# A change to a kernel

A Trainium2 kernel in raw Bass. Each change is traced through the code before it is run; then its result is given, and at the end why.

## The inputs

The reference program's inputs, by name, type and shape:

~~~text
x: float32 [8, 256, 512]
ctx_2048: float32 [8, 256, 512]
L0_xattn_ssm_kernel: float32 [32, 512]
L0_xattn_D: float32 [32]
L0_ffn_gate_w: float32 [16, 512]
L0_ffn_w_gate: float32 [16, 512, 352]
L0_ffn_w_up: float32 [16, 512, 352]
L0_ffn_w_down: float32 [16, 352, 512]
L0_ffn_sw_gate: float32 [512, 704]
L0_ffn_sw_up: float32 [512, 704]
L0_ffn_sw_down: float32 [704, 512]
~~~

## The kernel

This version passes the check below. Parts that the changes do not touch are left out, as marked.

~~~python
import concourse.bass as bass
from concourse import mybir
from contextlib import ExitStack
fp32 = mybir.dt.float32
fp32r = mybir.dt.float32r
bf16 = mybir.dt.bfloat16
int32 = mybir.dt.int32
ALU = mybir.AluOpType
ACT = mybir.ActivationFunctionType
AX = mybir.AxisListType
P = 128
PASSES = ((0, 0), (0, 1), (1, 0))
def wait(eng, sem, value):
    if not (isinstance(value, int) and value <= 0):
        eng.wait_ge(sem, value)
def xattn_moe_kernel(nc, x, ctx, taps, skip, gate_w, w_gate, w_up, w_down, sw_gate, sw_up, sw_down, out):
    B, ROWS, L = x.shape
    H = taps.shape[0]
    HD = ROWS // H
    E, _, I = w_gate.shape
    IS = sw_gate.shape[1]
    CAP, TOPK, EPS = 256, 4, 1e-5
    T = B * ROWS
    LB = L // P
    GH = 4
    GR = GH * HD
    NG = H // GH
    TR = P // B
    TT = GR // TR
    GT = TT * P
# ... lines 31 to 34 left out
    SJ = -(-IS // P)
    SK = [min(P, IS - j * P) for j in range(SJ)]
    ORDER = [SJ - 1] + list(range(SJ - 1))
    REST = SK[-1]
    UP = IS + E
    EJ = -(-I // P)
    EK = [min(P, I - j * P) for j in range(EJ)]
    HALVES = CAP // P
    NT = NG * TT
    TE = NT * E
# ... lines 45 to 56 left out
    with es:
        def sem(name):
            return es.enter_context(nc.semaphore(name))
# ... lines 60 to 63 left out
        def place(name, shape, dt):
            size = 1
            for n in shape[1:]:
                size *= n
            size = -(-size * (2 if dt == bf16 else 4) // 32) * 32
            t = nc.alloc_sbuf_tensor_at(name, shape, dt, offset=cursor[0])
            cursor[0] += size
            assert cursor[0] <= arena_base + arena_bytes, (name, cursor[0])
            return t
# ... lines 73 to 78 stand in the diff
        colmod_i = place("colmod_i", [P, P], int32)
        row_i = place("row_i", [P, 3], int32)
        row_f = place("row_f", [P, 3], fp32)
        iota_c = place("iota_c", [P, P], bf16)
# ... lines 83 to 88 stand in the diff
        xstat = place("xstat", [P, TT, 6], fp32)
        xmv = place("xmv", [P, TT, 2], fp32)
# ... lines 91 to 101 left out
        sw = place("sw", [P, LB, 2, UP + IS], fp32r)
# ... lines 103 to 105 left out
        sil = place("sil", [P, 2, CAP], fp32)
        mid = place("mid", [P, 2, CAP], fp32)
        stage_at = cursor[0]
        midh = place("midh", [P, SJ, CAP], fp32r)
        midl = place("midl", [P, SJ, CAP], fp32r)
# ... lines 111 to 143 left out
        skip_t = place("skip_t", [H, 1], fp32)
        cursor[0] = xT_at
        gate_rows = place("gate_rows", [E, L], fp32)
        PADW = E + 8
        cursor[0] = spare_at
        scp = place("scp", [P, NT, PADW], fp32)
# ... lines 150 to 167 stand in the diff
        in_half = place("in_half", [P, HALVES, TE], bf16)
        assert cursor[0] <= spare_at
        cursor[0] = spare_end
        ew0 = place("ew0", [P, LB, 2, 2 * I], fp32r)
        ed0 = place("ed0", [P, EJ, 2, L], fp32r)
        raw_w0 = place("raw_w0", [P, LB, 2 * I], fp32)
        raw_d0 = place("raw_d0", [P, EJ, L], fp32)
# ... lines 175 to 180 stand in the diff
        slot_b = place("slot_b", [P, HALVES], fp32)
        slot_rows = place("slot_rows", [P, E, HALVES], int32)
# ... lines 183 to 185 left out
        raw_d = [raw_d0, place("raw_d1", [P, EJ, L], fp32)]
        ew = [ew0, place("ew1", [P, LB, 2, 2 * I], fp32r)]
        assert cursor[0] <= shared_at + LB * 2 * (UP + IS) * 4
        ed = [ed0, place("ed1", [P, EJ, 2, L], fp32r)]
# ... lines 190 to 192 left out
        yb = es.enter_context(nc.psum_tensor("yb", [P, LB, 512], fp32))
        gu = es.enter_context(nc.psum_tensor("gu", [P, 2, 512], fp32))
        mb = es.enter_context(nc.psum_tensor("mb", [P, 2, 512], fp32))
# ... lines 196 to 210 left out
        consts = sem("consts")
# ... lines 212 to 224 left out
        d_mul, d_sum = sem("d_mul"), sem("d_sum")
# ... lines 226 to 228 left out
        lgT_ok, lg_tr, lg_ok = sem("lgT_ok"), sem("lg_tr"), sem("lg_ok")
        gu_mm, sil_ok, mid_ok, mid_h, mid_l = sem("gu_mm"), sem("sil_ok"), sem("mid_ok"), sem("mid_h"), sem("mid_l")
        rest_l = sem("rest_l")
# ... lines 232 to 240 stand in the diff
        e_mm, e_sil, e_mid, e_midh, e_midl = sem("e_mm"), sem("e_sil"), sem("e_mid"), sem("e_midh"), sem("e_midl")
        e_dn, e_ok = sem("e_dn"), sem("e_ok")
# ... lines 243 to 249 stand in the diff
        def low_done(eng, piece):
            if piece in POOL_PIECES:
# ... lines 252 to 258 left out
        def whole(n):
            return isinstance(n, int) and n < GH
        def whole_kv(n):
# ... lines 262 to 267 stand in the diff
        def by_tile(t, tiles):
            return t[:].rearrange("p (e n) -> p n e", n=NT)[:, tiles, :]
        def width(tiles):
            return tiles.stop - tiles.start
# ... lines 272 to 408 left out
        def _(pe):
# ... lines 410 to 446 left out
            def prep_ctx(g):
                pe.wait_ge(ctx_in, 32 * g + 32)
                wait(pe, n_l, TT * (g - 1))
                for t in range(TT):
                    wait(pe, q_ev, TT * (g - 1) + t + 1)
                    transposes(mb[:, t, :], lambda c: c_t[:, t, c * P:(c + 1) * P]).then_inc(c_tr, 1)
            def prep_q(g):
                wait(pe, lg_ok, g - 1)
                for t in range(TT):
                    pe.wait_ge(x_nrm, TT * g + t + 1)
                    pe.wait_ge(k_ev, TT * g + t + 1)
                    transposes(mb[:, t, :], lambda c: xq[:, t, (LB - 1 - c) * P:(LB - c) * P]).then_inc(q_tr, 1)
# ... lines 459 to 464 left out
            def normalised(g):
                for t in range(TT):
                    pe.wait_ge(t_nrm, TT * g + t + 1)
                    pe.wait_ge(x1_ok, TT * g + t + 1)
                    transposes(mb[:, t, :], lambda c: xn[:, t, c * P:(c + 1) * P]).then_inc(n_tr, 1)
            def router_waits(g):
                pe.wait_ge(lgT_ok, g + 1)
                pe.wait_ge(n_l, TT * g + TT)
                if not isinstance(g, int) or g < NG - 1:
                    pe.wait_ge(k_ev, TT * g + TT * 2)
            def router(g):
                at = SK[-1]
                for t in range(TT):
# ... lines 478 to 485 stand in the diff
                    low_done(pe, 3)
                pe.wait_ge(n_h, TT * g + TT)
# ... lines 488 to 513 stand in the diff
                for t in tiles:
                    cols = slice(t * P, (t + 1) * P)
                    if -1 in chunks:
                        pe.matmul(gu[:, t, :], midh[0:2 * REST, SJ - 1, cols], sd[0:2 * REST, SJ - 1, 0, :],
                                  start=True, stop=False)
                        pe.matmul(gu[:, t, :], midh[0:2 * REST, SJ - 1, cols], sd[0:2 * REST, SJ - 1, 1, :],
                                  start=False, stop=False)
                    for j in chunks:
                        if j < 0:
                            continue
# ... lines 524 to 529 stand in the diff
                    if SJ - 2 in chunks:
                        last.then_inc(dn_mm, 1)
# ... lines 532 to 559 left out
            pe.wait_ge(consts, 2)
# ... lines 561 to 582 left out
            normalised(NG - 1)
            down(NG - 2, [1], range(2, SJ - 1))
# ... lines 585 to 601 stand in the diff
                    last = pe.matmul(yb[:, 2, 0:HALVES * 6], onehot[:, t, :],
                                     VH[:, bass.ds(col, 1), :, :].rearrange("p a h c -> p (a h c)"),
                                     start=(t == 0), stop=(t == NT - 1))
                last.then_inc(sl_mm, 1)
# ... lines 606 to 611 stand in the diff
            def expert_gu(e, k, j):
                m = EK[j]
                if j == 0:
                    pe.wait_ge(ew_h, LB * e + LB)
                    pe.wait_ge(ew_l, LB * e + LB)
                    pe.wait_ge(g_h, HALVES * e + HALVES)
# ... lines 618 to 623 stand in the diff
                        for a, b in PASSES:
                            col = u * I + j * P
                            last = pe.matmul(egu[j][0:m, u * CAP:(u + 1) * CAP], ew[k][:, c, a, col:col + m],
                                             xgT[k][:, c, b, :], start=(c == 0 and (a, b) == PASSES[0]),
                                             stop=(c == LB - 1 and (a, b) == PASSES[-1]))
                last.then_inc(e_mm, 1)
            def expert_down(e, k):
                pe.wait_ge(e_midh, EJ * e + EJ)
                pe.wait_ge(e_midl, EJ * e + EJ)
                pe.wait_ge(ed_h, e + 1)
                pe.wait_ge(ed_l, e + 1)
                for h in range(HALVES):
                    wait(pe, e_ok, HALVES * e - HALVES + h + 1)
                    for j in range(EJ):
                        for a, b in PASSES:
                            lhs = (midh, midl)[a]
                            last = pe.matmul(mb[:, h, :], lhs[0:EK[j], EJ * k + j, h * P:(h + 1) * P],
                                             ed[k][0:EK[j], j, b, :], start=(j == 0 and (a, b) == PASSES[0]),
                                             stop=(j == EJ - 1 and (a, b) == PASSES[-1]))
                    last.then_inc(e_dn, 1)
# ... lines 644 to 662 stand in the diff
                if next2:
                    slots(e + 2)
# ... lines 665 to 668 left out
            def last_unit(e, k):
                expert_gu(e, k, 0)
                expert_down(e - 1, 1 - k)
                expert_gu(e, k, 1)
# ... lines 673 to 681 stand in the diff
            unit(0, 0, False, True)
            for e in range(1, E - 2):
# ... lines 684 to 687 left out
        def _(act):
            def split_shared(piece):
                if piece < LB:
# ... lines 691 to 693 left out
                    act.activation(sw[:, piece, 0, UP:UP + IS], raw[:, IS:2 * IS], ACT.Copy).then_inc(sw_h, 1)
# ... lines 695 to 717 left out
            def evacuate(dst, g, arrived, signal, free, free_at):
                for t in range(TT):
# ... lines 720 to 722 left out
                    act.activation(tile, mb[:, t, :].rearrange("p (c w) -> p c w", c=LB), ACT.Copy).then_inc(signal, 1)
            def round_kv(n, s):
                act.wait_ge(kv_m, n)
                if isinstance(n, int) and n == GH + 1:
                    act.wait_ge(conv, n - 2)
# ... lines 728 to 741 stand in the diff
                act.wait_ge(mid_ok, SJ * g + i + 1)
                wait(act, dn_mm, TT * g)
                act.activation(midh[0:m, j, :], mid[0:m, i % 2, :], ACT.Copy).then_inc(mid_h, 1)
            def round_tokens(g):
                for t in range(TT):
                    act.wait_ge(n_tr, TT * g + t + 1)
                    wait(act, gu_mm, SJ * g)
                    act.activation(xT[:, :, 0, t * P:(t + 1) * P], mb[:, t, :].rearrange("p (c k) -> p c k", c=LB),
                                   ACT.Copy).then_inc(n_h, 1)
            def keep_scores(g):
                act.wait_ge(lg_tr, g + 1)
                act.activation(logits[:, bass.ds(g, 1), :].rearrange("p a e -> p (a e)"), mb[:, 1, 0:TT * E],
                               ACT.Copy).then_inc(lg_ok, 1)
            def exponents(i):
                tiles = ROUND[i]
                act.wait_ge(rt, i + 1)
                act.activation(scp[:, tiles, 0:E], rep[:, tiles, 0:E], ACT.Exp).then_inc(rt_exp, 1)
# ... lines 759 to 817 left out
            act.activation(sw[:, :, 0, IS:UP], mb[:, 0, 0:LB * E].rearrange("p (c e) -> p c e", c=LB),
                           ACT.Copy).then_inc(gate_h, 1)
# ... lines 820 to 824 left out
            evacuate(qT, 1, q_tr, q_ev, d_mul, 0)
# ... lines 826 to 829 left out
                steps(g, True, True)
# ... lines 831 to 839 stand in the diff
                act.activation(ew[k][:, c, 0, :], raw_w[k][:, c, :], ACT.Copy).then_inc(ew_h, 1)
            def split_d(e, k):
                act.wait_ge(rawd_in[k], 32 * ((e - k) // 2) + 32 if isinstance(e, int) else e * 16 + (32 - 16 * k))
                wait(act, e_dn, HALVES * e - HALVES)
                act.activation(ed[k][:, 0:2, 0, :], raw_d[k][:, 0:2, :], ACT.Copy)
                act.activation(ed[k][0:EK[2], 2, 0, :], raw_d[k][0:EK[2], 2, :], ACT.Copy).then_inc(ed_h, 1)
            def weigh(e, k):
# ... lines 847 to 850 left out
                for h in range(HALVES):
                    act.wait_ge(e_dn, HALVES * e + h + 1)
                    wait(act, added, 16 * HALVES * (e - 1))
                    act.activation(weighed[k][:, h, :], mb[:, h, :], ACT.Copy, scale=slot_wts[:, e, h:h + 1]).then_inc(e_ok, 1)
            def round_rows(e, k):
                for h in range(HALVES):
                    act.wait_ge(g_tr, HALVES * e + h + 1)
                    wait(act, e_mm, EJ * e - EJ)
                    act.activation(xgT[k][:, :, 0, h * P:(h + 1) * P],
                                   yb[:, h, :].rearrange("p (c n) -> p c n", c=LB), ACT.Copy).then_inc(g_h, 1)
            def e_silu(e, k, j):
                m, s = EK[j], (EJ * k + j) % 2
                act.wait_ge(e_mm, EJ * e + j + 1)
                wait(act, e_mid, EJ * e + j - 1)
                act.activation(sil[0:m, s, :], egu[j][0:m, 0:CAP], ACT.Silu).then_inc(e_sil, 1)
            def e_round(e, k, j):
                m, s = EK[j], (EJ * k + j) % 2
                act.wait_ge(e_mid, EJ * e + j + 1)
                wait(act, e_dn, HALVES * e - HALVES)
                act.activation(midh[0:m, EJ * k + j, :], mid[0:m, s, :], ACT.Copy).then_inc(e_midh, 1)
# ... lines 871 to 884 left out
            def last_unit(e, k):
# ... lines 886 to 890 left out
                for j in range(1, EJ):
# ... lines 892 to 903 stand in the diff
            round_rows(0, 0)
# ... lines 905 to 911 left out
        def _(pool):
            made = [0]
            def const(ins, after=True):
                ins.then_inc(consts, 1)
                made[0] += 1
                pool.wait_ge(consts, made[0])
            pool.memset(pad[:], 0.0).then_inc(pad_ok, 1)
            const(pool.memset(ident[:], 0.0))
            const(pool.affine_select(out=ident[:], in_=ident[:], compare_op=ALU.not_equal, fill=1.0, base=0,
                                     pattern=[[-1, P]], channel_multiplier=1))
            const(pool.memset(half_neg[:], -0.5))
# ... lines 923 to 929 stand in the diff
            def inverse(rs, nb, ve, nm, steps, ready, count, used, signal):
                pool.wait_ge(ready, count)
                wait(pool, used, TT * (count - 1))
                pool.tensor_tensor(rs[:], ve[:], half_neg[:], ALU.pow).then_inc(steps, 1)
                pool.wait_ge(steps, count)
                pool.tensor_tensor(nb[:], nm[:], rs[:], ALU.mult).then_inc(signal, 1)
# ... lines 936 to 963 left out
            def low_mid(g, i):
                j = ORDER[i]
                m = SK[j]
                pool.wait_ge(mid_h, SJ * g + i + 1)
                wait(pool, dn_mm, TT * g)
                pool.tensor_tensor(midl[0:m, j, :], mid[0:m, i % 2, :], midh[0:m, j, :].bitcast(fp32), ALU.subtract)\
                    .then_inc(mid_l, 1)
# ... lines 971 to 1029 left out
            parts = [0]
            def weights(i):
                tiles = ROUND[i]
                w, left = by_tile(wt, tiles), by_tile(wrest, tiles)
                part = lambda c: V[:, :, c:c + 1].rearrange("p (e n) a -> p n (e a)", n=NT)[:, tiles, :]
# ... lines 1035 to 1063 left out
            def scatter(e, k):
# ... lines 1065 to 1067 left out
                for h in range(HALVES):
                    pool.wait_ge(e_ok, HALVES * e + h + 1)
# ... lines 1070 to 1072 left out
                    pool.indirect_dma_start(out_rows, bass.IndirectOffsetOnAxis(slot_rows[:, e, h:h + 1], 0),
                                            weighed[k][:, h, :], None, bounds_check=T - 1, oob_is_err=False,
                                            compute_op=ALU.add).then_inc(added, 16)
            def unit(e, k, before, next2):
                if next2:
                    gather(e + 2, k)
# ... lines 1079 to 1088 stand in the diff
                unit(e, e % 2, True, True)
            unit(E - 2, 0, True, False)
# ... lines 1091 to 1093 left out
        def _(dve):
            links = [0]
            def link(ins):
                links[0] += 1
                ins.then_inc(chain, 1)
                dve.wait_ge(chain, links[0])
# ... lines 1100 to 1132 left out
            def multiply(n, g, hl):
# ... lines 1134 to 1138 left out
                def blocks(lo, hi):
                    for d in range(HD):
                        w = (HD - d) * B
                        pair = yb[:, lo:hi, POFF[d]:POFF[d] + w].rearrange("p c (a u) -> p c a u", u=2)
                        first = q[:, lo:hi, 0:w].rearrange("p c (a u) -> p c a u", u=2)
# ... lines 1144 to 1154 left out
            def add_up(n, g, hl):
                s = hl % 2
                dve.wait_ge(d_mul, n + 1)
# ... lines 1158 to 1161 left out
            def add_x(g):
                if isinstance(g, int) and g == 0:
                    low_done(dve, 2)
                for t in range(TT):
                    dve.wait_ge(o_tr, TT * g + t + 1)
                    wait(dve, dn_ok, TT * (g - 1))
                    dve.tensor_tensor(x1_tile(g, t), mb[:, t, ::-1], x_tile(g, t), ALU.add).then_inc(x1_ok, 1)
# ... lines 1169 to 1172 left out
            def low_tokens(g):
                for t in range(TT):
                    dve.wait_ge(n_h, TT * g + t + 1)
                    wait(dve, gu_mm, SJ * g)
                    cols = slice(t * P, (t + 1) * P)
                    dve.tensor_tensor(xT[:, :, 1, cols], mb[:, t, :].rearrange("p (c n) -> p c n", c=LB),
                                      xT[:, :, 0, cols].bitcast(fp32), ALU.subtract).then_inc(n_l, 1)
            def middle(g, i):
                m = SK[ORDER[i]]
                dve.wait_ge(sil_ok, SJ * g + i + 1)
                wait(dve, mid_h, SJ * g + max(i - 1, 0))
# ... lines 1184 to 1190 stand in the diff
                wait(dve, dn_mm, TT * g)
                dve.tensor_tensor(midh[REST:2 * REST, SJ - 1, :], mid[0:REST, 0, :],
                                  midh[0:REST, SJ - 1, :].bitcast(fp32), ALU.subtract).then_inc(rest_l, 1)
            def low_mid(g, i):
                j = ORDER[i]
                dve.wait_ge(mid_h, SJ * g + i + 1)
                wait(dve, dn_mm, TT * g)
                dve.tensor_tensor(midl[:, j, :], mid[:, i % 2, :], midh[:, j, :].bitcast(fp32), ALU.subtract)\
                    .then_inc(last_l, 1)
            def chunk_sum(g, tiles=range(TT)):
                for t in tiles:
                    dve.wait_ge(dn_mm, TT * g + t + 1)
                    wait(dve, out_out, 16 * TT * g)
                    dve.tensor_tensor(yo[:, t, :], gu[:, t, :], x1_tile(g, t), ALU.add).then_inc(dn_ok, 1)
            def scores(i):
                tiles = ROUND[i]
                dve.wait_ge(lg_ok, tiles.stop // TT)
                src = logits[:].rearrange("p g (t e) -> p (g t) e", e=E)[:, tiles, :]
                link(dve.tensor_reduce(r_max[:, tiles], src, AX.X, ALU.max))
                dve.tensor_tensor(rep[:, tiles, 0:E], src,
                                  r_max[:, tiles].unsqueeze(2).broadcast_to([P, width(tiles), E]),
                                  ALU.subtract).then_inc(rt, 1)
            def start_round_one():
# ... lines 1214 to 1216 left out
                dve.memset(scp[:, :, E:PADW], -1.0)
                dve.memset(reset[:], 1.0)
                scores(0)
            def slot_columns():
                col = lambda c: V[:, :, c:c + 1].rearrange("p c a -> p (c a)")
# ... lines 1222 to 1280 stand in the diff
                if not prep:
                    start_round_one()
# ... lines 1283 to 1295 left out
                for hl in range(1, GH):
# ... lines 1297 to 1300 left out
                    if isinstance(g, int) and g == 0 and hl == 2:
                        dve.wait_ge(gate_h, 1)
                        dve.tensor_tensor(sw[:, :, 1, IS:UP], mb[:, 0, 0:LB * E].rearrange("p (c e) -> p c e", c=LB),
                                          sw[:, :, 0, IS:UP].bitcast(fp32), ALU.subtract).then_inc(gate_l, 1)
                    if post and hl == 1:
                        low_rest(g - 1)
                    if post:
                        middle(g - 1, 2 * hl - 1)
                    if prep and hl == 1:
                        prep_stats(g + 1)
                    for piece in extra[hl:hl + 1]:
# ... lines 1312 to 1318 stand in the diff
            dve.wait_ge(taps_in, 32)
            dve.wait_ge(pad_ok, 1)
            link(dve.tensor_copy(pad[:, 0:L], tap_rows[:, ::-1]))
            dve.tensor_tensor(pad[:, L - 1:L], pad[:, L - 1:L], skip_t[:], ALU.add).then_inc(pad_whole, 1)
            dve.wait_ge(pad_whole, 1)
            link(dve.tensor_copy(padhl[:, 0, :], pad[:]))
            dve.tensor_tensor(padhl[:, 1, :], pad[:], padhl[:, 0, :].bitcast(fp32), ALU.subtract).then_inc(taps_hl, 1)
            prep_stats(0)
            dve.wait_ge(k_ev, TT)
            for d in range(3):
                w = (HD - d) * B
                last = dve.tensor_tensor(kv[:, 0, :, POFF[d]:POFF[d] + w], kT[:, 0, :, 0:w],
                                         kT[:, 0, :, d * B:HD * B], ALU.mult)
            last.then_inc(kv0_m, 1)
            dve.wait_ge(consts, N_CONST)
            dve.tensor_scalar(row_i[:, 1:2], row_i[:, 0:1], B - 1, None, ALU.bitwise_and)
            link(dve.tensor_scalar(row_i[:, 2:3], row_i[:, 0:1], B.bit_length() - 1, None, ALU.logical_shift_right))
            link(dve.tensor_copy(row_f[:], row_i[:]))
# ... lines 1337 to 1343 stand in the diff
            split_shared(2)
            steps(1, True, True, False, (4, 5, None, 6))
            steps(2, True, True, True)
            with dve.Fori(3, NG - 1) as g:
# ... lines 1348 to 1355 stand in the diff
            def one_hot(e):
                wait(dve, sl_mm, e)
                places_e = rank_in[:, bass.ds(e * NT, NT)]
                dve.tensor_tensor(onehot[:], iota_c[:].unsqueeze(1).broadcast_to([P, NT, P]),
                                  places_e.unsqueeze(2).broadcast_to([P, NT, P]), ALU.is_equal).then_inc(oh_ok, 1)
            def decode(e, k):
                dve.wait_ge(sl_mm, e + 1)
                wait(dve, dec[2], e)
                dve.tensor_copy(slot_f[:], yb[:, 2, 0:6 * HALVES].rearrange("p (h c) -> p h c", c=6))\
                    .then_inc(sl_cp, 1)
                dve.wait_ge(sl_cp, e + 1)
                col = lambda i: slot_f[:, :, i:i + 1].rearrange("p h a -> p (h a)")
                dve.scalar_tensor_tensor(out=slot_a[:], in0=col(0), scalar=float(ROWS), in1=col(1),
                                         op0=ALU.mult, op1=ALU.add).then_inc(dec[0], 1)
                dve.tensor_reduce(slot_wts[:, e, :], slot_f[:, :, 3:6], AX.X, ALU.add)
                dve.wait_ge(dec[0], e + 1)
                dve.scalar_tensor_tensor(out=slot_b[:], in0=col(2), scalar=-FAR, in1=slot_a[:],
                                         op0=ALU.mult, op1=ALU.add).then_inc(dec[1], 1)
                dve.wait_ge(dec[1], e + 1)
                dve.tensor_scalar(slot_rows[:, e, :], slot_b[:], FAR, None, ALU.add).then_inc(sl_ok, 1)
                dve.engine_nop().then_inc(dec[2], 1)
            def low_w(e, k, c):
                dve.wait_ge(ew_h, LB * e + c + 1)
                wait(dve, e_mm, EJ * e - EJ)
                dve.tensor_tensor(ew[k][:, c, 1, :], raw_w[k][:, c, :], ew[k][:, c, 0, :].bitcast(fp32),
                                  ALU.subtract).then_inc(ew_l, 1)
            def low_rows(e, k):
                for h in range(HALVES):
                    dve.wait_ge(g_h, HALVES * e + h + 1)
                    wait(dve, e_mm, EJ * e - EJ)
                    cols = slice(h * P, (h + 1) * P)
# ... lines 1387 to 1395 left out
            def e_low(e, k, j):
                m, s = EK[j], (EJ * k + j) % 2
                dve.wait_ge(e_midh, EJ * e + j + 1)
                wait(dve, e_dn, HALVES * e - HALVES)
                dve.tensor_tensor(midl[0:m, EJ * k + j, :], mid[0:m, s, :],
                                   midh[0:m, EJ * k + j, :].bitcast(fp32), ALU.subtract).then_inc(e_midl, 1)
            def low_d(e, k):
                dve.wait_ge(ed_h, e + 1)
                wait(dve, e_dn, HALVES * e - HALVES)
                dve.tensor_tensor(ed[k][:, 0:2, 1, :], raw_d[k][:, 0:2, :], ed[k][:, 0:2, 0, :].bitcast(fp32),
                                   ALU.subtract)
                dve.tensor_tensor(ed[k][0:EK[2], 2, 1, :], raw_d[k][0:EK[2], 2, :],
                                   ed[k][0:EK[2], 2, 0, :].bitcast(fp32), ALU.subtract).then_inc(ed_l, 1)
            def unit(e, k, before, next2):
# ... lines 1410 to 1420 left out
                if next2:
                    decode(e + 2, k)
                e_middle(e, k, 1)
                low_rows(e + 1, 1 - k)
# ... lines 1425 to 1432 stand in the diff
                low_d(e, k)
                for j in range(EJ):
# ... lines 1435 to 1467 stand in the diff
            unit(E - 2, 0, True, False)
            last_unit(E - 1, 1)
            dve.wait_ge(e_ok, HALVES * E)
# ... lines 1471 to 1491 left out
~~~

## The check

Each version is built for the chip and then run in the instruction-level simulator with its race detector on. The run must end, and the outputs must be finite and agree with the reference within bounds. A version can fail by a data race, a semaphore race, a deadlock, NaN or inf, wrong values, a read of memory that it has not written, or a refusal by the build. The simulator fills memory that was never written with NaN and refuses most reads of bytes that still belong to an earlier tile.

## Change 1, to the kernel above

~~~diff
--- before.py
+++ after.py
@@ -73,6 +73,7 @@
         ident = place("ident", [P, P], fp32)
         same_b = place("same_b", [P, P], bf16)
         before_in_b = place("before_in_b", [P, P], bf16)
+        own_b = place("own_b", [P, P], bf16)
         earlier_b = place("earlier_b", [P, P], bf16)
         later_row = place("later_row", [P, P], bf16)
         col_i = place("col_i", [P, P], int32)
@@ -83,6 +84,7 @@
         tok_i = place("tok_i", [P, TE], int32)
         carrier = place("carrier", [P, 3], fp32)
         carrier_d = place("carrier_d", [P, 2], fp32)
+        warm = place("warm", [P, 1], fp32)
         half_neg = place("half_neg", [P, TT], fp32)
         logits = place("logits", [P, NG, TT * E], fp32)
         lgT = place("lgT", [P, GT], fp32)
@@ -150,18 +152,17 @@
         rep = place("rep", [P, NT, PADW], fp32)
         top8 = place("top8", [P, NT, 8], fp32)
         r_max = place("r_max", [P, NT], fp32)
+        r_all = place("r_all", [P, NT], fp32)
         r_sum = place("r_sum", [P, NT], fp32)
         r_rec = place("r_rec", [P, NT], fp32)
-        chosen = place("chosen", [P, TE], fp32)
+        chosen_b = place("chosen_b", [P, TE], bf16)
         reset = place("reset", [P, TE], fp32)
         wt = place("wt", [P, TE], fp32)
         wtmp = place("wtmp", [P, TE], fp32)
         wrest = place("wrest", [P, TE], fp32)
         V = place("V", [P, TE, 6], bf16)
-        run = place("run", [P, TE], fp32)
-        excl_b = place("excl_b", [P, TE], bf16)
+        run_b = place("run_b", [P, TE], bf16)
         tot_b = place("tot_b", [P, TE], bf16)
-        chosen_b = place("chosen_b", [P, TE], bf16)
         assert cursor[0] <= spare_end
         cursor[0] = zone
         VH = place("VH", [P, TE, HALVES, 6], bf16)
@@ -175,6 +176,7 @@
         xg = [place(f"xg{k}", [P, HALVES, L], fp32) for k in range(2)]
         onehot = place("onehot", [P, NT, P], bf16)
         rank = place("rank", [P, TE], fp32)
+        upper = place("upper", [P, TE], fp32)
         rank_in = place("rank_in", [P, TE], fp32)
         slot_f = place("slot_f", [P, HALVES, 6], fp32)
         slot_a = place("slot_a", [P, HALVES], fp32)
@@ -232,9 +234,11 @@
         last_l = sem("last_l")
         dn_mm, dn_ok = sem("dn_mm"), sem("dn_ok")
         rt, rt_exp, rt_mm = sem("rt"), sem("rt_exp"), sem("rt_mm")
+        rt_tot = sem("rt_tot")
         rt_c = sem("rt_c")
         rt_go, rt_step, rt_w = sem("rt_go"), sem("rt_step"), sem("rt_w")
         ew_h, ew_l, ed_h, ed_l = sem("ew_h"), sem("ew_l"), sem("ed_h"), sem("ed_l")
+        vals_ok = sem("vals_ok")
         oh_ok, sl_mm, sl_ok, sl_cp = sem("oh_ok"), sem("sl_mm"), sem("sl_ok"), sem("sl_cp")
         chain = sem("chain")
         g_tr, g_h, g_l = sem("g_tr"), sem("g_h"), sem("g_l")
@@ -243,7 +247,7 @@
         xg_zero = sem("xg_zero")
         dec = [sem("dec0"), sem("dec1"), sem("dec2")]
         carried = [sem("carried0"), sem("carried1")]
-        N_CONST = 9
+        N_CONST = 8
         SW_PIECES = LB + SJ // 2
         POOL_PIECES = (0, 1, 3)
         DVE_PIECES = [p for p in range(SW_PIECES) if p not in POOL_PIECES]
@@ -262,6 +266,10 @@
             if n < 2:
                 return kv[:, n, :, :]
             return kv_more[n - 2][:]
+        def gu_bank(g, i):
+            if isinstance(g, int) and g == NG - 1 and i in (2, 3):
+                return yb[:, 2 * i - 3, :]
+            return gu[:, i % 2, :]
         def by_halves(n):
             return isinstance(n, int) and n < GH
         ROUND = [slice(0, TT * (NG - 2)), slice(TT * (NG - 2), NT)]
@@ -478,8 +486,9 @@
                     last = pe.transpose(mb[:, 1, t * E:(t + 1) * E], lgT[at:at + E, t * P:(t + 1) * P],
                                         ident[at:at + E, at:at + E])
                 last.then_inc(lg_tr, 1)
-            def gate_up(g, i):
+            def gate_up(g, i, parts=range(2)):
                 j = ORDER[i]
+                bank = gu_bank(g, i)
                 if isinstance(g, int) and g == 0 and i == 0:
                     pe.wait_ge(sw_h, LB)
                     low_done(pe, 2)
@@ -488,26 +497,34 @@
                 pe.wait_ge(n_l, TT * g + TT)
                 if i < TT:
                     wait(pe, dn_ok, TT * (g - 1) + i + 1)
+                elif isinstance(g, int) and g == NG - 1:
+                    if i < 4:
+                        pe.wait_ge(d_mul, H)
+                    else:
+                        pe.wait_ge(mid_ok, SJ * g + i - 3)
+                        pe.wait_ge(lgT_ok, g + 1)
                 else:
                     wait(pe, mid_ok, SJ * g + i - 1)
-                if i == TT:
-                    pe.wait_ge(lgT_ok, g + 1)
-                for u in range(2):
+                    if i == TT:
+                        pe.wait_ge(lgT_ok, g + 1)
+                for u in parts:
                     m = SK[j] + (E if j == SJ - 1 and u == 0 else 0)
                     for c in range(LB):
                         for a, b in PASSES:
                             col = u * UP + j * P
-                            last = pe.matmul(gu[0:m, i % 2, u * GT:(u + 1) * GT], sw[:, c, a, col:col + m],
+                            last = pe.matmul(bank[0:m, u * GT:(u + 1) * GT], sw[:, c, a, col:col + m],
                                              xT[:, c, b, :], start=(c == 0 and (a, b) == PASSES[0]),
                                              stop=(c == LB - 1 and (a, b) == PASSES[-1]))
-                last.then_inc(gu_mm, 1)
+                if 1 in parts:
+                    last.then_inc(gu_mm, 1)
             def down(g, tiles=range(TT), chunks=range(-1, SJ - 1)):
                 last_chunk = isinstance(g, int) and g == NG - 1
+                later_chunk = isinstance(g, int) and g == NG - 2
                 if isinstance(g, int) and g == 0:
                     pe.wait_ge(sw_h, SW_PIECES)
                     low_done(pe, SW_PIECES - 1)
-                pe.wait_ge(mid_h, SJ * g + SJ - (1 if last_chunk else 0))
-                pe.wait_ge(mid_l, (SJ - 1) * g + SJ - 1 - (2 if last_chunk else 0))
+                pe.wait_ge(mid_h, SJ * g + SJ - (1 if last_chunk or later_chunk else 0))
+                pe.wait_ge(mid_l, (SJ - 1) * g + SJ - 1 - (2 if last_chunk else 1 if later_chunk else 0))
                 if last_chunk:
                     pe.wait_ge(last_l, 1)
                 pe.wait_ge(rest_l, g + 1)
@@ -524,6 +541,9 @@
                         if last_chunk and t == 0 and j == SJ - 2:
                             pe.wait_ge(mid_h, SJ * g + SJ)
                             pe.wait_ge(last_l, 2)
+                        if later_chunk and t == 0 and j == SJ - 2:
+                            pe.wait_ge(mid_h, SJ * g + SJ)
+                            pe.wait_ge(mid_l, (SJ - 1) * g + SJ - 1)
                         for a, b in PASSES:
                             last = pe.matmul(gu[:, t, :], (midh, midl)[a][:, j, cols], sd[:, j, b, :],
                                              start=False, stop=(j == SJ - 2 and (a, b) == PASSES[-1]))
@@ -585,17 +605,19 @@
             gate_up(NG - 1, 0)
             router_waits(NG - 1)
             router(NG - 1)
-            for i in range(1, 3):
-                gate_up(NG - 1, i)
+            gate_up(NG - 1, 1)
+            gate_up(NG - 1, 2, range(0, 1))
             pe.wait_ge(rt_c, 1)
-            for lhs, rhs in ((before_in_b, chosen_b), (same_b, excl_b), (earlier_b, tot_b)):
-                last = pe.matmul(yb[:, 0, 0:TE], lhs[:], rhs[:], start=(lhs is before_in_b),
-                                 stop=(lhs is earlier_b))
-            last.then_inc(rt_mm, 1)
+            pe.matmul(yb[:, 0, 0:TE], own_b[:], chosen_b[:], start=True, stop=False)
+            pe.matmul(yb[:, 0, 0:TE], same_b[:], run_b[:], start=False, stop=False)
+            pe.wait_ge(rt_tot, 1)
+            pe.matmul(yb[:, 0, 0:TE], earlier_b[:], tot_b[:], start=False, stop=True).then_inc(rt_mm, 1)
+            gate_up(NG - 1, 2, range(1, 2))
             gate_up(NG - 1, 3)
-            gate_up(NG - 1, 4)
+            gate_up(NG - 1, 4, range(0, 1))
             def slots(e):
                 pe.wait_ge(oh_ok, e + 1)
+                pe.wait_ge(vals_ok, e // 2 + 1)
                 wait(pe, sl_cp, e)
                 for t in range(NT):
                     col = e * NT + t
@@ -606,6 +628,9 @@
             def rows_t(e, k):
                 pe.wait_ge(rows_in[k], 16 * HALVES * ((e - k) // 2) + 16 * HALVES if isinstance(e, int)
                            else e * (8 * HALVES) + (16 - 8 * k) * HALVES)
+                if isinstance(e, int) and e == 0:
+                    pe.wait_ge(sl_cp, 1)
+                    pe.wait_ge(mid_ok, SJ * (NG - 1) + 3)
                 for h in range(HALVES):
                     wait(pe, g_l, HALVES * e - HALVES + h + 1)
                     transposes(yb[:, h, :], lambda c: xg[k][:, h, c * P:(c + 1) * P]).then_inc(g_tr, 1)
@@ -618,6 +643,8 @@
                     pe.wait_ge(g_l, HALVES * e + HALVES)
                 if isinstance(e, int) and e == 0 and j < TT:
                     pe.wait_ge(dn_ok, TT * (NG - 1) + j + 1)
+                if isinstance(e, int) and e == 0 and j == TT:
+                    pe.wait_ge(mid_ok, SJ * (NG - 1) + 4)
                 wait(pe, e_mid, EJ * e - EJ + j + 1)
                 for u in range(2):
                     for c in range(LB):
@@ -644,19 +671,24 @@
             def last_down(e, k):
                 pe.wait_ge(ed_h, e + 1)
                 pe.wait_ge(ed_l, e + 1)
-                for j in range(EJ):
-                    pe.wait_ge(e_midh, EJ * e + j + 1)
-                    pe.wait_ge(e_midl, EJ * e + j + 1)
-                    for h in range(HALVES):
-                        if j == 0:
-                            pe.wait_ge(e_ok, HALVES * e - HALVES + h + 1)
-                        for a, b in PASSES:
-                            lhs = (midh, midl)[a]
-                            last = pe.matmul(mb[:, h, :], lhs[0:EK[j], EJ * k + j, h * P:(h + 1) * P],
-                                             ed[k][0:EK[j], j, b, :], start=(j == 0 and (a, b) == PASSES[0]),
-                                             stop=(j == EJ - 1 and (a, b) == PASSES[-1]))
-                        if j == EJ - 1:
-                            last.then_inc(e_dn, 1)
+                def part(j, h):
+                    for a, b in PASSES:
+                        last = pe.matmul(mb[:, h, :], (midh, midl)[a][0:EK[j], EJ * k + j, h * P:(h + 1) * P],
+                                         ed[k][0:EK[j], j, b, :], start=(j == 0 and (a, b) == PASSES[0]),
+                                         stop=(j == EJ - 1 and (a, b) == PASSES[-1]))
+                    if j == EJ - 1:
+                        last.then_inc(e_dn, 1)
+                pe.wait_ge(e_midh, EJ * e + EJ - 1)
+                pe.wait_ge(e_midl, EJ * e + EJ - 1)
+                for h in range(HALVES):
+                    pe.wait_ge(e_ok, HALVES * e - HALVES + h + 1)
+                    part(0, h)
+                part(1, 0)
+                pe.wait_ge(e_midh, EJ * e + EJ)
+                pe.wait_ge(e_midl, EJ * e + EJ)
+                part(2, 0)
+                part(1, 1)
+                part(2, 1)
             def unit(e, k, before, next2):
                 expert_gu(e, k, 0)
                 expert_gu(e, k, 1)
@@ -673,9 +705,10 @@
                 expert_gu(e, k, 2)
                 last_down(e, k)
             slots(0)
+            gate_up(NG - 1, 4, range(1, 2))
             gate_up(NG - 1, 5)
+            slots(1)
             down(NG - 1, [0])
-            slots(1)
             down(NG - 1, [1], range(-1, 2))
             rows_t(0, 0)
             down(NG - 1, [1], range(2, SJ - 1))
@@ -728,14 +761,18 @@
                 elif not whole(n - 2):
                     act.wait_ge(conv, n - 1)
                 act.activation(kvh[:, s, :, :], kv[:, s, :, :], ACT.Copy).then_inc(kv_h, 1)
+            def keep_logits(g):
+                m = REST
+                act.wait_ge(gu_mm, SJ * g + 1)
+                wait(act, lg_tr, g)
+                act.activation(lgT[m:m + E, :], gu[m:m + E, 0, 0:GT], ACT.Copy).then_inc(lgT_ok, 1)
             def silu(g, i):
                 m = SK[ORDER[i]]
                 act.wait_ge(gu_mm, SJ * g + i + 1)
                 wait(act, mid_ok, SJ * g + max(i - 1, 0))
-                act.activation(sil[0:m, i % 2, :], gu[0:m, i % 2, 0:GT], ACT.Silu).then_inc(sil_ok, 1)
-                if i == 0:
-                    wait(act, lg_tr, g)
-                    act.activation(lgT[m:m + E, :], gu[m:m + E, 0, 0:GT], ACT.Copy).then_inc(lgT_ok, 1)
+                act.activation(sil[0:m, i % 2, :], gu_bank(g, i)[0:m, 0:GT], ACT.Silu).then_inc(sil_ok, 1)
+                if i == 0 and not (isinstance(g, int) and g == NG - 1):
+                    keep_logits(g)
             def round_mid(g, i):
                 j = ORDER[i]
                 m = SK[j]
@@ -831,9 +868,17 @@
             steps(NG - 1, False, True)
             norm_tokens(NG - 1)
             round_tokens(NG - 1)
-            silu(NG - 1, 0)
+            act.wait_ge(consts, N_CONST)
+            act.activation(warm[:], half_neg[:, 0:1], ACT.Exp)
+            keep_logits(NG - 1)
             keep_scores(NG - 1)
             exponents(1)
+            silu(NG - 1, 0)
+            silu(NG - 1, 1)
+            act.wait_ge(rt_c, 1)
+            act.activation(tot_b[:].rearrange("p (e n) -> p e n", n=NT),
+                           run_b[:].rearrange("p (e n) -> p e n", n=NT)[:, :, NT - 1:NT].broadcast_to([P, E, NT]),
+                           ACT.Copy).then_inc(rt_tot, 1)
             def split_w(e, k, c):
                 act.wait_ge(raw_in[k], 32 * ((e - k) // 2) + 32 if isinstance(e, int) else e * 16 + (32 - 16 * k))
                 wait(act, e_mm, EJ * e - EJ)
@@ -892,12 +937,12 @@
                     e_silu(e, k, j)
                     e_round(e, k, j)
                 weigh(e, k)
+            split_w(0, 0, 0)
+            split_w(0, 0, 1)
             for i in range(SJ):
-                if i:
+                if i > 1:
                     silu(NG - 1, i)
                 round_mid(NG - 1, i)
-                if i in (2, 3):
-                    split_w(0, 0, i - 2)
             split_w(0, 0, 2)
             split_w(0, 0, 3)
             act.wait_ge(gu_mm, SJ * NG)
@@ -923,7 +968,6 @@
             const(pool.iota(col_i[:], [[1, P]], base=0, channel_multiplier=0))
             const(pool.iota(colmod_i[:], [[0, TR], [1, B]], base=0, channel_multiplier=0))
             const(pool.iota(row_i[:, 0:1], [[0, 1]], base=0, channel_multiplier=1))
-            const(pool.tensor_copy(iota_c[:], col_i[:]))
             const(pool.iota(tok_i[:], [[0, E], [TR, NT]], base=0, channel_multiplier=0))
             const(pool.memset(carrier[:], 0.0))
             assert made[0] == N_CONST
@@ -1079,10 +1123,11 @@
                 if before:
                     scatter(e - 1, 1 - k)
             weights(1)
-            for i in range(1, SJ - 2):
-                low_mid(NG - 1, i)
+            low_mid(NG - 1, 1)
             pool.wait_ge(xn_out, 16 * TT * NG)
             gather(0, 0)
+            low_mid(NG - 1, 2)
+            low_mid(NG - 1, 3)
             gather(1, 1)
             unit(0, 0, False, True)
             for e in range(1, E - 2):
@@ -1184,7 +1229,7 @@
                 wait(dve, mid_l, (SJ - 1) * g + max(i - 2, 0))
                 if i == 2:
                     dve.wait_ge(rest_l, g + 1)
-                dve.tensor_tensor(mid[0:m, i % 2, :], sil[0:m, i % 2, :], gu[0:m, i % 2, GT:2 * GT], ALU.mult)\
+                dve.tensor_tensor(mid[0:m, i % 2, :], sil[0:m, i % 2, :], gu_bank(g, i)[0:m, GT:2 * GT], ALU.mult)\
                     .then_inc(mid_ok, 1)
             def low_rest(g):
                 dve.wait_ge(mid_h, SJ * g + 1)
@@ -1222,59 +1267,50 @@
                 dve.tensor_scalar(col(0), reset[:], 0.0, row_f[:, 1:2], ALU.mult, ALU.add)
                 dve.tensor_scalar(col(1), tok_i[:], row_f[:, 2:3], None, ALU.add)
                 link(dve.memset(col(2), 1.0))
-            def softmax(i):
+                link(dve.memset(reset[:].rearrange("p (e n) -> p e n", n=NT)[:, :, 0:1], 0.0))
+            def find(i):
                 tiles = ROUND[i]
                 dve.wait_ge(rt_exp, i + 1)
-                link(dve.tensor_reduce(r_sum[:, tiles], scp[:, tiles, 0:E], AX.X, ALU.add))
-                link(dve.reciprocal(r_rec[:, tiles], r_sum[:, tiles]))
-                link(dve.tensor_tensor(rep[:, tiles, 0:E], scp[:, tiles, 0:E],
-                                       r_rec[:, tiles].unsqueeze(2).broadcast_to([P, width(tiles), E]), ALU.mult))
-                link(dve.tensor_copy(scp[:, tiles, 0:E], rep[:, tiles, 0:E]))
-            def find(i):
-                tiles = ROUND[i]
                 for t in range(tiles.start, tiles.stop):
                     last = dve.max(top8[:, t, :], scp[:, t, :])
                 link(last)
-            def top(i):
+            def choose(i):
                 tiles = ROUND[i]
-                link(dve.tensor_reduce(r_sum[:, tiles], top8[:, tiles, 0:TOPK], AX.X, ALU.add))
-                dve.memset(top8[:, tiles, TOPK:8], -1.0)
-                link(dve.tensor_scalar(r_sum[:, tiles], r_sum[:, tiles], 1e-20, None, ALU.add))
+                dve.tensor_reduce(r_sum[:, tiles], top8[:, tiles, 0:TOPK], AX.X, ALU.add)
+                link(dve.memset(top8[:, tiles, TOPK:8], -1.0))
                 for t in range(tiles.start, tiles.stop):
                     last = dve.match_replace(rep[:, t, :], top8[:, t, :], scp[:, t, :], -2.0)
+                link(last)
+                link(dve.tensor_tensor(by_tile(chosen_b, tiles), rep[:, tiles, 0:E], scp[:, tiles, 0:E],
+                                       ALU.not_equal))
+            def rates(i):
+                tiles = ROUND[i]
+                link(dve.tensor_reduce(r_all[:, tiles], scp[:, tiles, 0:E], AX.X, ALU.add))
+                link(dve.scalar_tensor_tensor(out=r_sum[:, tiles], in0=r_all[:, tiles], scalar=1e-20,
+                                              in1=r_sum[:, tiles], op0=ALU.mult, op1=ALU.add))
                 dve.reciprocal(r_rec[:, tiles], r_sum[:, tiles]).then_inc(rt_go, 1)
                 dve.wait_ge(rt_go, i + 1)
-            def choose(i):
-                tiles = ROUND[i]
-                link(dve.tensor_tensor(by_tile(chosen, tiles), rep[:, tiles, 0:E], scp[:, tiles, 0:E],
-                                       ALU.not_equal))
             def ranks():
-                link(dve.memset(reset[:].rearrange("p (e n) -> p e n", n=NT)[:, :, 0:1], 0.0))
-                dve.tensor_copy(chosen_b[:], chosen[:])
-                link(dve.tensor_tensor_scan(run[:], reset[:], chosen[:], 0.0, ALU.mult, ALU.add))
-                dve.tensor_tensor(excl_b[:], run[:], chosen[:], ALU.subtract)
-                dve.tensor_copy(tot_b[:].rearrange("p (e n) -> p e n", n=NT),
-                                run[:].rearrange("p (e n) -> p e n", n=NT)[:, :, NT - 1:NT]
-                                .broadcast_to([P, E, NT])).then_inc(rt_c, 1)
-            def places():
+                dve.tensor_tensor_scan(run_b[:], reset[:], chosen_b[:], 0.0, ALU.mult, ALU.add).then_inc(rt_c, 1)
+            def places(first, last):
+                cols = slice(first * NT, last * NT)
                 dve.wait_ge(rt_mm, 1)
-                link(dve.scalar_tensor_tensor(out=rank[:], in0=yb[:, 0, 0:TE], scalar=1.0, in1=chosen[:],
+                link(dve.scalar_tensor_tensor(out=rank[:, cols], in0=yb[:, 0, cols], scalar=1.0, in1=chosen_b[:, cols],
                                               op0=ALU.add, op1=ALU.mult))
-                link(dve.tensor_scalar(rank[:], rank[:], -1.0, None, ALU.add))
-                link(dve.tensor_scalar(wtmp[:], rank[:], float(P), None, ALU.is_ge))
-                dve.scalar_tensor_tensor(out=rank_in[:], in0=wtmp[:], scalar=-float(P), in1=rank[:],
+                link(dve.tensor_scalar(upper[:, cols], rank[:, cols], float(P + 1), None, ALU.is_ge))
+                dve.scalar_tensor_tensor(out=rank_in[:, cols], in0=upper[:, cols], scalar=-float(P), in1=rank[:, cols],
                                          op0=ALU.mult, op1=ALU.add)
-                dve.scalar_tensor_tensor(out=in_half[:, 0, :], in0=rank[:], scalar=0.0, in1=wtmp[:],
+                dve.scalar_tensor_tensor(out=in_half[:, 0, cols], in0=rank[:, cols], scalar=1.0, in1=upper[:, cols],
                                          op0=ALU.is_ge, op1=ALU.subtract)
-                link(dve.scalar_tensor_tensor(out=in_half[:, 1, :], in0=rank[:], scalar=float(CAP), in1=wtmp[:],
-                                              op0=ALU.is_lt, op1=ALU.mult))
+                link(dve.scalar_tensor_tensor(out=in_half[:, 1, cols], in0=rank[:, cols], scalar=float(CAP),
+                                              in1=upper[:, cols], op0=ALU.is_le, op1=ALU.mult))
             def values(first, last):
                 cols = slice(first * NT, last * NT)
                 for h in range(HALVES):
                     end = dve.tensor_tensor(VH[:, cols, h, :], V[:, cols, :],
                                             in_half[:, h, cols].unsqueeze(2)
                                             .broadcast_to([P, cols.stop - cols.start, 6]), ALU.mult)
-                link(end)
+                end.then_inc(vals_ok, 1)
             def steps(g, prep, post, chunk, extra=()):
                 if chunk:
                     add_x(g - 1)
@@ -1312,7 +1348,6 @@
                         if piece:
                             split_shared(piece)
                     if not prep and hl == 1:
-                        softmax(0)
                         find(0)
                         slot_columns()
             dve.memset(carrier_d[:], 0.0)
@@ -1337,7 +1372,9 @@
             dve.tensor_scalar(later_row[:], col_i[:], row_f[:, 0:1], None, ALU.is_gt)
             dve.tensor_scalar(earlier_b[:], colmod_i[:], row_f[:, 1:2], None, ALU.is_gt)
             link(dve.tensor_scalar(same_b[:], colmod_i[:], row_f[:, 1:2], None, ALU.is_equal))
+            dve.tensor_scalar(iota_c[:], col_i[:], 1.0, None, ALU.add)
             link(dve.tensor_tensor(before_in_b[:], same_b[:], later_row[:], ALU.mult))
+            link(dve.tensor_tensor(own_b[:], before_in_b[:], same_b[:], ALU.subtract))
             dve.wait_ge(first_out, 16)
             dve.wait_ge(taps_out, 16)
             steps(0, True, False, False)
@@ -1348,8 +1385,8 @@
                 steps(g, True, True, True)
             steps(NG - 1, False, True, True)
             add_x(NG - 1)
-            top(0)
             choose(0)
+            rates(0)
             chunk_sum(NG - 2, [0])
             low_tokens(NG - 1)
             chunk_sum(NG - 2, [1])
@@ -1425,8 +1462,8 @@
                 low_w(e + 1, 1 - k, 3)
                 e_low(e, k, 1)
                 low_d(e, k)
-                if isinstance(e, int) and e == 0:
-                    values(4, E)
+                if e and 2 * e + 2 < E:
+                    values(2 * e + 2, 2 * e + 4)
             def last_unit(e, k):
                 e_middle(e - 1, 1 - k, 2)
                 e_low(e - 1, 1 - k, 2)
@@ -1435,33 +1472,35 @@
                     e_middle(e, k, j)
                     e_low(e, k, j)
             scores(1)
+            find(1)
+            choose(1)
+            ranks()
+            rates(1)
+            places(0, 2)
+            one_hot(0)
             middle(NG - 1, 0)
-            softmax(1)
-            low_rest(NG - 1)
-            find(1)
-            top(1)
-            choose(1)
-            middle(NG - 1, 1)
-            ranks()
-            middle(NG - 1, 2)
-            places()
             dve.wait_ge(rt_w, 2)
             values(0, 2)
-            one_hot(0)
+            middle(NG - 1, 1)
+            decode(0, 0)
+            middle(NG - 1, 2)
+            low_rest(NG - 1)
+            one_hot(1)
             middle(NG - 1, 3)
-            decode(0, 0)
+            places(2, E)
             middle(NG - 1, 4)
             low_mid(NG - 1, 4)
+            low_w(0, 0, 0)
+            decode(1, 1)
             middle(NG - 1, 5)
-            one_hot(1)
+            low_w(0, 0, 1)
             low_mid(NG - 1, 5)
-            for c in range(LB):
-                low_w(0, 0, c)
+            low_w(0, 0, 2)
+            low_w(0, 0, 3)
             chunk_sum(NG - 1, [0])
-            decode(1, 1)
             low_rows(0, 0)
+            values(2, 4)
             chunk_sum(NG - 1, [1])
-            values(2, 4)
             unit(0, 0, False, True)
             for e in range(1, E - 2):
                 unit(e, e % 2, True, True)
~~~

### Trace

1. The diff, hunk by hunk.
- SBUF constants: `own_b` (bf16) and `warm` (fp32) are added.
- Router scratch: `r_all`, `run_b` and `upper` are added. `chosen`, `run` and `excl_b` go, and `chosen_b` moves.
- Semaphores `rt_tot` and `vals_ok` are added. `N_CONST` goes from 9 to 8.
- `gu_bank`: in group NG-1, i=2 uses `yb[:,1,:]` and i=3 uses `yb[:,3,:]`.
- PE `gate_up`: gains `parts`, a bank choice and new `d_mul`/`mid_ok` waits. `down` splits its waits for NG-2.
- PE tail: rank matmuls use `own_b`, `run_b` and `tot_b`. `slots` waits `vals_ok`; `rows_t` and `expert_gu` gain waits; `last_down` is reordered; `slots(1)` moves before `down(NG-1,[0])`.
- ACT: `keep_logits` is split out, a warming Exp is added, silu 0 and 1 come after `exponents(1)`, `tot_b` is written there, and `split_w` moves earlier.
- Pool: the `iota_c` copy goes, and `gather(0,0)` precedes `low_mid` 2 and 3.
- DVE: the softmax is removed, `choose`/`rates`/`ranks`/`places`/`values` are rewritten, `iota_c` becomes col+1, `own_b` is built, and the tail after `steps(NG-1)` is reordered.

2. `N_CONST`. One `const(pool.tensor_copy(iota_c...))` is removed and 9 becomes 8, with `assert made[0] == N_CONST` matching. DVE now writes `iota_c` after `wait_ge(consts, N_CONST)`, and its reader `one_hot` is also on DVE, with later `link` waits between. The new ACT access `act.activation(warm[:], half_neg[:, 0:1], ACT.Exp)` follows `act.wait_ge(consts, N_CONST)`, so `half_neg` is written. Both close.

3. Rank arithmetic. Does `own_b` give the right rank? `own_b = before_in_b - same_b`, and `run_b` is inclusive. The old sum was before·chosen + same·(run - chosen); the new one is (before - same)·chosen + same·run, the same value. `places` now keeps rank+1, or 0 when not chosen, since the line subtracting 1 is gone. The tests become `P + 1` with is_ge, `1.0` with is_ge and `CAP` with is_le; `iota_c` becomes 1..128. For rank+1 = 129, upper = 1 and rank_in = 1, the first slot of half 1. For an unchosen token, 0 matches no column. The encoding agrees.

4. Removed softmax. With unnormalised exponents, `rates` forms r_sum = top-4 sum + 1e-20·r_all, which is the old 1e-20 term scaled by the total. Weights become exp divided by that sum, the same ratio. The padding of -1.0 stays below every exponent. This closes.

5. PSUM banks in the last group. Can `gate_up(NG-1,4)` overwrite `gu` bank 0 too soon? It waits `mid_ok >= SJ*g + 1`, so middle 0 has read the bank, and `lgT_ok >= g+1`, so the logits are kept. For i=5 it waits `SJ*g + 2`, and middle 1 is the reader of bank 1. Banks yb 1 and yb 3 are taken after `d_mul >= H`, when DVE has read the convolution results. The rank matmuls use yb bank 0 and the slots use yb bank 2. `rows_t(0,0)` writes yb 0 and 1 after `mid_ok >= SJ*(NG-1)+3`, which covers the i=2 reader. These waits are ample, provided the counts arrive.

6. Router exchange. PE waits `rt_c`, then `rt_tot`. DVE runs `scores(1)`, `find(1)`, `choose(1)` and `ranks()`; the last increments `rt_c`. ACT has by then issued `exponents(1)`, silu 0 and silu 1. Could silu 1 block? It needs `gu_mm >= SJ*g+2`, from `gate_up(NG-1,1)`, which PE issues before its `rt_c` wait. Its other wait is `mid_ok >= SJ*g`, met by the previous group. ACT then writes `tot_b` and increments `rt_tot`. `rt_mm` follows and `places(0,2)` passes. No cycle here.

7. DVE tail, by hand, with g = NG-1. The new order is `places(0, 2)`, `one_hot(0)`, `middle(g,0)`, `wait_ge(rt_w, 2)`, `values(0,2)`, `middle(g,1)`, `decode(0,0)`, `middle(g,2)`, `low_rest(g)`, `one_hot(1)`, `middle(g,3)`.
- `middle(g,0)`: `sil_ok >= SJ*g+1` comes from ACT's silu 0. It writes `mid[:,0,:]` and brings `mid_ok` to SJ*g+1.
- `middle(g,1)`: `sil_ok >= SJ*g+2` comes from silu 1, and the wait is `mid_h >= SJ*g`. It writes `mid[:,1,:]`.
- `decode(0,0)`: needs `sl_mm >= 1`. PE reaches `slots(0)` after gate_up 2, 3 and the first part of 4; of `mid_ok`, part 4 needs only SJ*g+1. `vals_ok >= 1` comes from `values(0,2)`. It passes.
- `middle(g,2)`: slot i%2 = 0 again. The question is whether `mid[:,0,:]` has been fully used.

8. The waits of `middle` at i=2 are the printed ones: `sil_ok >= SJ*g + 3`, `mid_h >= SJ*g + 1`, the `mid_l` wait, and `if i == 2: dve.wait_ge(rest_l, g + 1)`. With g = NG-1 the last needs `rest_l >= NG`. The increment is in `low_rest`: `dve.tensor_tensor(midh[REST:2 * REST, SJ - 1, :], mid[0:REST, 0, :], ...).then_inc(rest_l, 1)`. It is a DVE instruction.

9. Count of `rest_l`. `steps(g, prep, post, ...)` calls `low_rest(g - 1)` when `post and hl == 1`. `steps(0, True, False, False)` has post false. `steps(1, ...)`, `steps(2, ...)`, the `Fori(3, NG - 1)` body and `steps(NG - 1, False, True, True)` have it true. That is one increment for each of groups 0 to NG-2, NG-1 in all. The NGth belongs to `low_rest(NG - 1)`, which now stands directly after `middle(NG - 1, 2)` in the same DVE stream. Before the change it stood between middle 0 and middle 1, so the wait was met.

10. Could another engine supply the missing count? Pool's `low_mid` increments `mid_l`, DVE's own increments `last_l`, and ACT's `round_mid` increments `mid_h`. PE only waits for `rest_l`, in `down` at `g + 1`, which fits one increment per group. Some bodies are left out, but an extra increment would make the guard at `g + 1` pass before the remainder was read, against its purpose. So DVE stands at `rest_l >= NG` while holding NG-1, and the only instruction able to raise it is behind the wait.

11. Effect elsewhere. ACT runs `round_mid(NG-1,0)` and `round_mid(NG-1,1)`, then silu 2, then waits in `round_mid(NG-1,2)` for `mid_ok = SJ*g+3`. PE finishes gate_up 5 and `slots(0)`, then waits in `slots(1)` for `oh_ok >= 2`, as `one_hot(1)` is also behind the DVE wait. Nothing feeds back into `rest_l`. The wait also guards a real hazard: middle 2 rewrites the slot that `low_rest` still has to read, so the order itself is wrong, but the wait stops it before bytes are lost.

12. Remaining places. `vals_ok` is asked for as `e // 2 + 1`; `values(0,2)`, `values(2,4)` and later pairs in the units supply it. `values(2,4)` stands after `low_rows(0,0)`, while `slots(2)` comes in unit 0. But `slots(1)` needs only vals_ok 1. In `last_down`, each bank keeps j order 0, 1, 2, with `start` at j=0. No earlier fault appears there.

13. Weighing. The self-wait on `rest_l` holds on every schedule, and no race, NaN or wrong value is certain before it. New operands and the small SBUF growth show no refusal. The forecast is a hang in the last group's tail, with DVE in `middle(NG - 1, 2)` waiting for its own later `low_rest(NG - 1)`.

Verdict before the run: it deadlocks (chance of passing: 2 in 100).

### Result

The version deadlocked.

~~~text
DeadlockException: Deadlock detected!
simulate(): machine quiescent with 6 timeline(s) still parked — deadlock:
  Core 0: DVE waits for an instruction of its own.
  The program has branches, so an instruction said to be still to come may never run.
  Core 0: DVE is stuck at I-8114 (TensorTensor, kernel.py:1232): rest_l (Sem171) is 7 and must be >= 8. DVE I-8117 (TensorTensor, kernel.py:1237) would add 1, but comes 2 instructions after this wait, on the same engine.
  Core 0: ACT is stuck at I-5085 (EventSemaphore, just before kernel.py:781): mid_ok (Sem168) is 44 and must be >= 45. DVE I-8114 (TensorTensor, kernel.py:1232) would add 1, but DVE is stuck at it; 3 more instructions would add to it.
  Core 0: SP is stuck at I-407 (DMACopy, kernel.py:315): dn_ok (Sem174) is 14 and must be >= 15. DVE I-8168 (TensorTensor, kernel.py:1249) would add 1, but comes 32 instructions after I-8114, where DVE is stuck; 1 more instruction would add to it.
  Core 0: PL is stuck at I-6535 (EventSemaphore, just before kernel.py:1013): mid_h (Sem169) is 44 and must be >= 45. ACT I-5086 (Activation, kernel.py:781) would add 1, but comes 1 instruction after I-5085, where ACT is stuck; 3 more instructions would add to it.
  Core 0: PE is stuck at I-2429 (EventSemaphore, just before kernel.py:624): oh_ok (Sem188) is 1 and must be >= 2. DVE I-8119 (TensorTensor, kernel.py:1396) would add 1, but comes 3 instructions after I-8114, where DVE is stuck; 14 more instructions would add to it.
~~~

## Trying a fix

Steps 8 and 9 found this fault: DVE I-8114 in `middle(NG - 1, 2)` needs `rest_l` 8 and holds 7, while I-8117 of `low_rest(NG - 1)` stands behind it. The repair puts `low_rest` ahead, which also keeps its slot of `mid` intact.

~~~diff
--- before.py
+++ after.py
@@ -1484,6 +1484,6 @@
             middle(NG - 1, 1)
             decode(0, 0)
+            low_rest(NG - 1)
             middle(NG - 1, 2)
-            low_rest(NG - 1)
             one_hot(1)
             middle(NG - 1, 3)
~~~

`low_rest` needs `mid_h` of SJ*(NG-1)+1, which ACT's `round_mid(NG - 1, 0)` gives after middle 0, without middle 2. It then raises `rest_l` to 8 and middle 2 passes. No count or tile size changes. The remaining risk is a later fault that the hang hid: `places(2, E)` reads yb bank 0 late, and the reordered `slots(1)`, expert units and `last_down` have not run yet. The printed waits appear to cover them. Chance of passing: 82 in 100.

The patched version passed the check.

The run passed, which confirms that the swapped order ends the hang and that no later fault shows in the simulator; the patched version was not run on a chip. The patch cures the fault: the remainder is read before its slot is rewritten, with the `rest_l` wait unchanged. It gives up only the changed place of `low_rest(NG - 1)` behind middle 2. By the printed waits, directly after `middle(NG - 1, 1)` would be another place to mend it; that order was not run. The try's view that the later waits hold rests partly on left-out lines, such as parts of the bodies of `unit`; for the order that was run, the simulator's pass settles it.

## Why change 1 failed

An engine's stream cannot pass a wait that cannot reach its count without an increment standing later in that same stream. The rule comes from the code and the message. Before the change, `low_rest(NG - 1)` stood ahead of `middle(NG - 1, 1)`, so the count was complete before middle 2 asked for it.

A chip would hang too (not run there): "Debugging Trainium Hangs" in the Trainium skill lists unsatisfiable semaphore waits as a cause.

The trace in hindsight. Steps 8 and 9 decided it and hold. Step 11's forecast of the other engines is borne out: ACT at `mid_ok` 45 = 6·7+3 and PE in `slots(1)` at `oh_ok` 2. Step 10 leaned partly on left-out bodies and on the purpose of the guard in `down`; the message names I-8117 as the increment and confirms it. The pass of the patched version, which differs from the failing one only in this order, supports the closures on rank encoding, bank reuse and `vals_ok` in the simulator; it settles nothing about the chip.

To carry over. When calls on one engine are reordered, check each wait that a moved call makes, or that it is moved past, against the increments made by that same engine. An increment that the wait cannot do without must be issued earlier in the stream.
